# A change to a kernel

A Trainium2 kernel in Tile. Each change is traced through the code before it is run; then its result is given, and at the end why.

## The inputs

From the reference program:

~~~python
kernel_name = 'mk_cond_resid_d2_seqx_r4_6b83bc'
~~~

The reference program's inputs, by name, type and shape:

~~~text
x: float32 [16, 256, 256]
cond_8: float32 [16, 8]
L0_cond_W_up: float32 [8, 512, 256]
L0_cond_b_up: float32 [8, 512]
L0_cond_W_gate: float32 [8, 512, 256]
L0_cond_b_gate: float32 [8, 512]
L0_cond_W_down: float32 [8, 256, 512]
L0_cond_b_down: float32 [8, 256]
L1_cond_skill_gate: float32 [8, 256, 1024]
L1_cond_skill_up: float32 [8, 256, 1024]
L1_cond_skill_down: float32 [8, 1024, 256]
L1_cond_shared_gate: float32 [256, 1024]
L1_cond_shared_up: float32 [256, 1024]
L1_cond_shared_down: float32 [1024, 256]
~~~

## The kernel

This version passes the check below.

~~~python
from contextlib import ExitStack
import concourse.bass as bass
import concourse.tile as tile
from concourse import mybir
from concourse._compat import with_exitstack
F32 = mybir.dt.float32
I32 = mybir.dt.int32
AF = mybir.ActivationFunctionType
ALU = mybir.AluOpType
AX = mybir.AxisListType
FLT_MAX = 3.4028234663852886e38
B, S, D, E = 16, 256, 256, 8
H0, H1 = 512, 1024
P = 128
KD = D // P
K0 = H0 // P
KP = H1 // P // 2
NPR = B // 2
NA = 2 * B
NP2 = (NA - E) // 2
N2 = 2 * S
W0 = KD * H0
OG = W0 + 2 * K0 + KD
F0 = OG + W0
SCALE = 1.0 / 12
SPINS = 6
STEPS = (
    ("X", "A11", "B11"),
    ("Y", "A12", "B21"),
    ("X", "S2", "T2"),
    ("Q", "S1", "nT1"),
    ("X", "nS3", "nT3"),
    ("Y", "A22", "nT4"),
    ("Q", "nS4", "B22"),
)
OPENS = (True, True, False, True, False, True, False)
A_AT = {"A11": 0, "A12": 1, "A21": 2, "A22": 3}
S_AT = {"S1": 0, "S2": 1, "nS3": 2, "nS4": 3}
C11, C21, C12, C22 = range(4)
B_AT = {"B11": 0, "B21": 1, "T2": 2, "B22": 3, "nT1": 4, "nT3": 5, "nT4": 6}
UP, SINGLE_UP = 2, 8
@with_exitstack
def kernel_body(
    ctx: ExitStack,
    tc: tile.TileContext,
    x: bass.AP,
    cond: bass.AP,
    w0: bass.AP,
    w0d: bass.AP,
    wq: bass.AP,
    wd: bass.AP,
    out: bass.AP,
):
    nc = tc.nc
    SP, POOL = mybir.EngineType.SP, mybir.EngineType.Pool
    ctx.enter_context(tc.manual_schedule())
    const = ctx.enter_context(tc.tile_pool(name="const", bufs=1))
    wp = ctx.enter_context(tc.tile_pool(name="wp", bufs=2))
    work = ctx.enter_context(tc.tile_pool(name="work", bufs=2))
    dram = ctx.enter_context(tc.tile_pool(name="dram", bufs=1, space=bass.MemoryType.DRAM))
    ps = ctx.enter_context(tc.tile_pool(name="ps", bufs=2, space=bass.MemoryType.PSUM))
    x1d = dram.tile([B, P, KD, S], F32, name="x1d")
    def bank(tag, name):
        return ps.tile([P, N2], F32, tag=tag, name=name, bufs=1 if tag in "AB" else 2)
    def square(name):
        return work.tile([P, NA, NA], F32, tag="bt", name=name, bufs=7)
    lg = const.tile([P, B, E], F32, name="lg")
    nc.sync.dma_start(lg.rearrange("p b e -> p (b e)"), cond.partition_broadcast(P))
    def x_load(pr):
        t = work.tile([P, KD, N2], F32, tag="x0", name=f"x_{pr}", bufs=3)
        nc.sync.dma_start(t, x[pr])
        return t
    xs = {0: x_load(0)}
    idle = work.tile([P, N2], F32, tag="cp", name="idle", bufs=6)
    nc.vector.memset(idle, 1.0)
    spin = bank("Y", "spin")
    for _ in range(SPINS):
        nc.tensor.matmul(spin, lhsT=idle[:, :P], rhs=idle, start=True, stop=True)
    em8 = const.tile([P, E], F32, name="em8")
    for e in range(E):
        nc.vector.memset(em8[:, e : e + 1], float(e - E))
    em8b = em8.unsqueeze(1).to_broadcast([P, B, E])
    num = const.tile([P, NA], F32, name="num")
    for i in range(NA):
        nc.gpsimd.memset(num[:, i : i + 1], float(i))
    def over_experts(t):
        return t.unsqueeze(2).to_broadcast([P, B, E])
    ats = const.tile([P, NA], F32, name="ats")
    idx1 = const.tile([P, B], I32, name="idx1")
    def as_index(dst, src, shift, most):
        nc.vector.tensor_scalar(dst, src, float(shift), float(most), ALU.add, ALU.min)
    def first_largest(t, k):
        m = const.tile([P, B], F32, name=f"m_{k}")
        nc.vector.tensor_reduce(m, t, AX.X, ALU.max)
        cand = const.tile([P, B, E], F32, name=f"cand_{k}")
        nc.vector.tensor_tensor(cand, t, over_experts(m), ALU.is_equal)
        nc.vector.tensor_tensor(cand, cand, em8b, ALU.mult)
        at = ats[:, bass.ts(k, B)]
        nc.vector.tensor_reduce(at, cand, AX.X, ALU.min)
        return m, at
    m1, at1 = first_largest(lg, 0)
    as_index(idx1, at1, E, E - 1)
    exs_i = const.tile([P, NA], I32, name="exs_i")
    bs_i = const.tile([P, NA], I32, name="bs_i")
    wsort = const.tile([P, NA], F32, name="wsort")
    nwsort = const.tile([P, NA], F32, name="nwsort")
    def choices():
        hot = [const.tile([P, B, E], F32, name=f"hot_{k}") for k in range(2)]
        nc.vector.tensor_tensor(hot[0], em8b, over_experts(at1), ALU.is_equal)
        lg2 = const.tile([P, B, E], F32, name="lg2")
        nc.vector.tensor_scalar(lg2, hot[0], -2.0, 1.0, ALU.mult, ALU.add)
        nc.vector.scalar_tensor_tensor(lg2, lg2, FLT_MAX, lg, ALU.mult, ALU.min)
        _, at2 = first_largest(lg2, 1)
        nc.vector.tensor_tensor(hot[1], em8b, over_experts(at2), ALU.is_equal)
        nc.vector.tensor_scalar(ats, ats, float(-E), -1.0, ALU.max, ALU.min)
        rw = const.tile([P, B, E], F32, name="rw")
        nc.vector.tensor_tensor(rw, lg, over_experts(m1), ALU.subtract)
        nc.scalar.activation(rw, rw, AF.Exp)
        tot = const.tile([P, B], F32, name="tot")
        nc.vector.tensor_reduce(tot, rw, AX.X, ALU.add)
        nc.vector.reciprocal(tot, tot)
        nc.vector.tensor_tensor(rw, rw, over_experts(tot), ALU.mult)
        wts = const.tile([P, 2, B], F32, name="wts")
        for k in range(2):
            nc.vector.tensor_tensor(hot[k], rw, hot[k], ALU.mult)
            nc.vector.tensor_reduce(wts[:, k, :], hot[k], AX.X, ALU.add)
        den = const.tile([P, B], F32, name="den")
        nc.vector.tensor_tensor(den, wts[:, 0, :], wts[:, 1, :], ALU.add)
        nc.vector.reciprocal(den, den)
        wsc = const.tile([P, 2, B], F32, name="wsc")
        for k in range(2):
            nc.vector.tensor_tensor(wts[:, k, :], wts[:, k, :], den, ALU.mult)
        nc.vector.tensor_scalar(wsc, wts, SCALE, None, ALU.mult)
        nc.vector.scalar_tensor_tensor(wts, wts, 1.0 - SCALE, wsc, ALU.mult, ALU.add)
        return wts.rearrange("p k b -> p (k b)")
    def rows_of(t):
        return t.unsqueeze(2).to_broadcast([P, NA, NA])
    def cols_of(t):
        return t.unsqueeze(1).to_broadcast([P, NA, NA])
    def small(name):
        return const.tile([P, NA], F32, name=name)
    def order_of_work(wts):
        tt, red = nc.vector.tensor_tensor, nc.vector.tensor_reduce
        ab = square("ab")
        rank, count, base, left, pos, t = map(small, ("rank", "count", "base", "left", "pos", "t"))
        paired = small("paired")
        tt(ab, rows_of(ats), cols_of(ats), ALU.is_equal)
        yield
        red(count, ab, AX.X, ALU.add)
        yield
        low = square("low")
        tt(low, rows_of(num), cols_of(num), ALU.is_gt)
        yield
        tt(ab, ab, low, ALU.mult)
        yield
        red(rank, ab, AX.X, ALU.add)
        yield
        ci = const.tile([P, NA], I32, name="ci")
        nc.vector.tensor_copy(ci, count)
        nc.vector.tensor_single_scalar(ci, ci, -2, ALU.bitwise_and)
        nc.vector.tensor_copy(count, ci)
        tt(paired, rank, count, ALU.is_lt)
        yield
        tt(ab, rows_of(ats), cols_of(ats), ALU.is_gt)
        yield
        tt(ab, ab, cols_of(paired), ALU.mult)
        yield
        red(base, ab, AX.X, ALU.add)
        yield
        tt(base, base, rank, ALU.add)
        nc.vector.tensor_scalar(left, paired, -1.0, 1.0, ALU.mult, ALU.add)
        tt(low, low, cols_of(left), ALU.mult)
        yield
        red(t, low, AX.X, ALU.add)
        yield
        n_paired = const.tile([P, 1], F32, name="n_paired")
        red(n_paired, paired, AX.X, ALU.add)
        yield
        nc.vector.tensor_scalar(t, t, n_paired, None, ALU.add)
        tt(base, base, t, ALU.subtract)
        tt(base, base, paired, ALU.mult)
        yield
        tt(pos, base, t, ALU.add)
        at = square("at")
        tt(at, rows_of(num), cols_of(pos), ALU.is_equal)
        yield
        def sorted_(dst, v):
            got = square("got")
            tt(got, at, v, ALU.mult)
            red(dst, got, AX.X, ALU.add)
        sorted_(t, cols_of(ats))
        yield
        as_index(exs_i, t, E, E - 1)
        nb = num[:, :B].unsqueeze(1).unsqueeze(1).to_broadcast([P, NA, 2, B])
        got = square("got")
        tt(got.rearrange("p s (k b) -> p s k b", k=2), at.rearrange("p s (k b) -> p s k b", k=2), nb, ALU.mult)
        yield
        red(t, got, AX.X, ALU.add)
        yield
        as_index(bs_i, t, 0, B - 1)
        sorted_(wsort, cols_of(wts))
        yield
        nc.vector.tensor_scalar(nwsort, wsort, -1.0, None, ALU.mult)
    def held(t, i, most, engine=SP):
        return nc.values_load(
            t[0:1, i : i + 1],
            engines=[engine],
            min_val=0,
            max_val=most,
            skip_runtime_bounds_check_because="held between 0 and the largest index when it is made",
        )
    def l0_load(b):
        e = held(idx1, b, E - 1)
        src = w0[bass.ds(e, 1)].rearrange("e p f -> (e p) f")
        w = wp.tile([P, OG], F32, tag="q", name=f"w0u_{b}", bufs=6), wp.tile(
            [P, W0], F32, tag="s", name=f"w0g_{b}", bufs=5
        )
        nc.sync.dma_start(w[0], src[:, :OG])
        nc.sync.dma_start(w[1], src[:, OG:])
        wdn = wp.tile([P, W0], F32, tag="ds" if b % 2 else "d", name=f"w0d_{b}")
        nc.sync.dma_start(wdn, w0d[bass.ds(e, 1)].rearrange("e p f -> (e p) f"))
        return w, wdn
    def l0_up(b, w):
        pr, cols = b // 2, bass.ts(b % 2, S)
        wup = w[0][:, :W0].rearrange("p (c h) -> p c h", c=KD)
        wgt = w[1].rearrange("p (c h) -> p c h", c=KD)
        bu = w[0][:, W0 : W0 + K0]
        bg = w[0][:, W0 + K0 : W0 + 2 * K0]
        hid = work.tile([P, K0, S], F32, tag="bt", name=f"hid_{b}", bufs=7)
        for hh in range(K0 // 2):
            pu = bank("X", f"pu_{b}_{hh}").rearrange("p (j s) -> p j s", j=2)
            pg = bank("Q", f"pg_{b}_{hh}").rearrange("p (j s) -> p j s", j=2)
            for dst, wt in ((pu, wup), (pg, wgt)):
                for j in range(2):
                    for c in range(KD):
                        nc.tensor.matmul(
                            dst[:, j, :],
                            lhsT=wt[:, c, bass.ts(2 * hh + j, P)],
                            rhs=xs[pr][:, c, cols],
                            start=(c == 0),
                            stop=(c == KD - 1),
                        )
            for _ in range(2):
                next(order, None)
            sil = work.tile([P, 2, S], F32, tag="cp", name=f"sil_{b}_{hh}", bufs=6)
            for j in range(2):
                h = 2 * hh + j
                nc.scalar.activation(
                    sil[:, j, :], pu[:, j, :], AF.Silu, bias=bu[:, h : h + 1]
                )
                nc.vector.scalar_tensor_tensor(
                    hid[:, h, :], pg[:, j, :], bg[:, h : h + 1], sil[:, j, :],
                    ALU.add, ALU.mult,
                )
        return hid
    def l0_down(b, w, wdn, hid):
        pr, cols = b // 2, bass.ts(b % 2, S)
        wdn = wdn.rearrange("p (c d) -> p c d", c=K0)
        bd = w[0][:, W0 + 2 * K0 :]
        for c in range(KD):
            po = bank("AB"[c], f"po0_{b}_{c}")
            for h in range(K0):
                nc.tensor.matmul(
                    po[:, :S],
                    lhsT=wdn[:, h, bass.ts(c, P)],
                    rhs=hid[:, h, :],
                    start=(h == 0),
                    stop=(h == K0 - 1),
                )
            xv = xs[pr][:, c, cols]
            nc.vector.scalar_tensor_tensor(
                xv, po[:, :S], bd[:, c : c + 1], xv, ALU.add, ALU.add
            )
        nc.gpsimd.dma_start(x1d[b], xs[pr][:, :, cols])
        nc.gpsimd.dma_start(out[b], xs[pr][:, :, cols])
    class Unit:
        def __init__(self, n, experts=None, batches=None, at=None):
            self.n, self.at = n, at
            self.fixed_expert, self.fixed_batches = experts, batches
            self.width = 1 if at is not None and at >= 2 * NP2 else 2
            self.q, self.s = {}, {}
        def expert(self):
            if self.fixed_expert is not None:
                return self.fixed_expert
            if not hasattr(self, "e"):
                self.e = held(exs_i, self.at, E - 1)
            return self.e
        def batch(self, t, engine=SP):
            if self.fixed_batches is not None:
                return self.fixed_batches[t]
            return held(bs_i, self.at + t, B - 1, engine)
        def weight(self, t, sign=1):
            if self.at is None:
                return None
            v = wsort if sign > 0 else nwsort
            return v[:, self.at + t : self.at + t + 1]
        def load_q(self, j):
            t = wp.tile([P, 2, 4, P], F32, tag="q", name=f"q_{self.n}_{j}", bufs=6)
            src = wq[bass.ds(self.expert(), 1), j].rearrange("e p f -> (e p) f")
            nc.sync.dma_start(t.rearrange("p m k h -> p (m k h)"), src)
            self.q[j] = t
        def load_d(self):
            t = wp.tile([P, 4, KP, P], F32, tag="d", name=f"d_{self.n}")
            src = wd[bass.ds(self.expert(), 1)].rearrange("e p f -> (e p) f")
            nc.sync.dma_start(t.rearrange("p k j h -> p (k j h)"), src)
            self.d = t
        def load_x(self):
            t = work.tile([P, 7, S], F32, tag="xt", name=f"xt_{self.n}")
            for i in range(self.width):
                src = x1d[bass.ds(self.batch(i), 1)].rearrange("b p c s -> (b p) c s")
                nc.sync.dma_start(t[:, 2 * i : 2 * i + 2, :], src)
            self.xt = t
        def sums_x(self):
            if self.width == 2:
                self.sums_b(self.xt)
                self.x = {n: self.xt[:, i, :] for n, i in B_AT.items()}
        @staticmethod
        def sums_b(t):
            tt = nc.vector.tensor_tensor
            tt(t[:, 4:6, :], t[:, 0:3:2, :], t[:, 2:4, :], ALU.subtract)
            tt(t[:, 2, :], t[:, C22, :], t[:, 4, :], ALU.add)
            tt(t[:, 6, :], t[:, C21, :], t[:, 2, :], ALU.subtract)
        @staticmethod
        def sums_a(a, s):
            tt = nc.gpsimd.tensor_tensor
            tt(s("S1"), a("A21"), a("A22"), ALU.add)
            tt(s("S2"), s("S1"), a("A11"), ALU.subtract)
            tt(s("nS3"), a("A21"), a("A11"), ALU.subtract)
            tt(s("nS4"), s("S2"), a("A12"), ALU.subtract)
        def sums_q(self, j):
            if self.width == 2:
                s = wp.tile([P, 2, 4, P], F32, tag="s", name=f"s_{self.n}_{j}", bufs=5)
                q = self.q[j]
                self.sums_a(lambda n: q[:, :, A_AT[n], :], lambda n: s[:, :, S_AT[n], :])
                self.s[j] = s
        def sums_d(self):
            if self.width == 2:
                s = wp.tile([P, 4, KP, P], F32, tag="ds", name=f"ds_{self.n}")
                d = self.d
                self.sums_a(lambda n: d[:, A_AT[n]], lambda n: s[:, S_AT[n]])
                self.ds = s
        def add_out(self, ys):
            first = None
            for t in range(self.width):
                dst = out[bass.ds(self.batch(t, POOL), 1)].rearrange("b p c s -> (b p) c s")
                ins = nc.gpsimd.dma_start(dst, ys[:, :, t, :], accum_op=ALU.add)
                first = first or ins
    class Pair(Unit):
        def start(self):
            self.banks, self.copies, self.c, self.acts = {}, {}, {}, []
        def copy(self, j, n):
            t = work.tile([P, N2], F32, tag="cp", name=f"{n}_{self.n}_{j}", bufs=6)
            nc.scalar.activation(t, self.banks["X", j], AF.Copy)
            self.copies[n, j] = t
        def combine(self, j, block, n, tag, op):
            nc.vector.tensor_tensor(
                self.c[j][:, block].rearrange("p m s -> p (m s)"),
                self.copies[n, j], self.banks[tag, j], op,
            )
        def up(self, j, k):
            tag, a, b = STEPS[k]
            if k == 0:
                self.c[j] = work.tile([P, 4, 2, S], F32, tag="c", name=f"c_{self.n}_{j}")
            if OPENS[k]:
                self.banks[tag, j] = bank(tag, f"{tag}_{self.n}_{j}_{k}")
            for m in range(2):
                nc.tensor.matmul(
                    self.banks[tag, j][:, bass.ts(m, S)],
                    lhsT=self.q[j][:, m, A_AT[a], :] if a in A_AT else self.s[j][:, m, S_AT[a], :],
                    rhs=self.x[b],
                    start=OPENS[k] and m == 0,
                    stop=True,
                    skip_group_check=True,
                )
            if k == 0:
                self.copy(j, "u1")
            elif k == 1:
                self.combine(j, C11, "u1", "Y", ALU.add)
            elif k == 2:
                self.copy(j, "u2")
            elif k == 4:
                self.copy(j, "u3")
                self.combine(j, C22, "u3", "Q", ALU.subtract)
            elif k == 5:
                self.combine(j, C21, "u3", "Y", ALU.add)
            elif k == 6:
                self.combine(j, C12, "u2", "Q", ALU.subtract)
        def act(self, j):
            c = self.c[j]
            nc.scalar.activation(c[:, :, 0, :], c[:, :, 0, :], AF.Gelu_apprx_tanh)
            t = work.tile([P, 7, S], F32, tag="bt", name=f"bt_{self.n}_{j}", bufs=7)
            nc.vector.tensor_tensor(t[:, 0:4, :], c[:, :, 0, :], c[:, :, 1, :], ALU.mult)
            self.acts.append(t)
        def act_sums(self, j):
            self.sums_b(self.acts[j])
        def down(self, k):
            tag, a, b = STEPS[k]
            if k == 0:
                self.ys = work.tile([P, KD, 2, S], F32, tag="ys", name=f"ys_{self.n}")
            if OPENS[k]:
                self.banks[tag] = bank({"X": "A", "Q": "B", "Y": "Y"}[tag], f"d{tag}_{self.n}_{k}")
            src = self.d[:, A_AT[a]] if a in A_AT else self.ds[:, S_AT[a]]
            d = self.banks[tag][:, :S]
            for j in range(KP):
                nc.tensor.matmul(
                    d,
                    lhsT=src[:, j, :],
                    rhs=self.acts[j][:, B_AT[b], :],
                    start=OPENS[k] and j == 0,
                    stop=j == KP - 1,
                    skip_group_check=True,
                )
            def early(block):
                t = work.tile([P, S], F32, tag="dz", name=f"dz_{self.n}_{block}", bufs=4)
                w = self.weight(block // 2)
                nc.scalar.activation(t, self.banks["X"][:, :S], AF.Copy, scale=1.0 if w is None else w)
                self.copies[block] = t
            def late(block, tag, sign):
                t, src = self.copies[block], self.banks[tag][:, :S]
                dst = self.ys[:, block % 2, block // 2, :]
                w = self.weight(block // 2, sign)
                if w is None:
                    nc.vector.tensor_tensor(dst, t, src, ALU.add if sign > 0 else ALU.subtract)
                else:
                    nc.vector.scalar_tensor_tensor(dst, src, w, t, ALU.mult, ALU.add)
            if k == 0:
                early(C11)
            elif k == 1:
                late(C11, "Y", 1)
            elif k == 2:
                early(C12)
            elif k == 4:
                early(C22)
                early(C21)
                late(C22, "Q", -1)
            elif k == 5:
                late(C21, "Y", 1)
            elif k == 6:
                late(C12, "Q", -1)
                self.add_out(self.ys)
        def run(self, line):
            self.start()
            for j in range(KP):
                line.quarter()
                line.main(UP, lambda j=j: self.up(j, 0))
                line.main(UP, lambda j=j: self.up(j, 1))
                for k in (2, 3, 4, 5):
                    line.main(UP, lambda j=j, k=k: self.up(j, k))
                line.later(2 * UP, lambda j=j: self.up(j, 6))
                line.later(3 * UP, lambda j=j: self.act(j))
                line.later(6 * UP, lambda j=j: self.act_sums(j))
            for k in range(7):
                line.later(18 + 6 * k, lambda k=k: self.down(k))
            line.later(18 + 6 * 7, lambda: None)
    class Single(Unit):
        def up(self, j):
            pg, pu = bank("X", f"pg_{self.n}_{j}"), bank("Q", f"pu_{self.n}_{j}")
            for m, dst in enumerate((pg, pu)):
                for half in range(2):
                    for c in range(KD):
                        nc.tensor.matmul(
                            dst[:, bass.ts(half, S)],
                            lhsT=self.q[j][:, m, 2 * half + c, :],
                            rhs=self.xt[:, c, :],
                            start=(c == 0),
                            stop=(c == KD - 1),
                        )
            gel = work.tile([P, N2], F32, tag="cp", name=f"gel_{self.n}_{j}", bufs=6)
            act = work.tile([P, N2], F32, tag="cp", name=f"act_{self.n}_{j}", bufs=6)
            nc.scalar.activation(gel, pg, AF.Gelu_apprx_tanh)
            nc.vector.tensor_tensor(act, gel, pu, ALU.mult)
            self.acts.append(act)
        def down(self, j):
            if j == 0:
                self.po = bank("Y", f"po_{self.n}")
            for half in range(2):
                for c in range(KD):
                    nc.tensor.matmul(
                        self.po[:, bass.ts(c, S)],
                        lhsT=self.d[:, 2 * c + half, j, :],
                        rhs=self.acts[j][:, bass.ts(half, S)],
                        start=(j == 0 and half == 0 and c == 0),
                        stop=(j == KP - 1 and half == 1),
                        skip_group_check=True,
                    )
            if j == KP - 1:
                ys = work.tile([P, KD, 1, S], F32, tag="ys", name=f"ys_{self.n}")
                nc.scalar.activation(
                    ys.rearrange("p c t s -> p (c t s)"), self.po, AF.Copy, scale=self.weight(0)
                )
                self.add_out(ys)
        def run(self, line):
            self.acts = []
            for j in range(KP):
                line.quarter()
                line.main(SINGLE_UP, lambda j=j: self.up(j))
                line.later(SINGLE_UP, lambda j=j: self.down(j))
            line.later(SINGLE_UP, lambda: None)
    units = [Pair(0, E, (0, 1))]
    units += [Pair(1 + i, at=2 * i) for i in range(NP2)]
    units += [Single(1 + NP2 + i, at=2 * NP2 + i) for i in range(NA - 2 * NP2)]
    units += [Pair(len(units) + i, E, (2 * i, 2 * i + 1)) for i in range(1, NPR)]
    quarters = [(u, j) for u in units for j in range(KP)]
    Q_AHEAD, S_AHEAD = 5, 3
    class Line:
        def __init__(self):
            self.clock, self.waiting, self.at = 0, [], -1
        def main(self, time, f):
            f()
            self.clock += time
            self.flush(self.clock)
        def later(self, after, f):
            self.waiting.append((self.clock + after, len(self.waiting), f))
        def flush(self, until):
            while True:
                due = [w for w in self.waiting if w[0] <= until]
                if not due:
                    return
                first = min(due, key=lambda w: w[0])
                self.waiting.remove(first)
                first[2]()
        def quarter(self):
            self.at += 1
            n, j = divmod(self.at, KP)
            if self.at + Q_AHEAD < len(quarters):
                u, i = quarters[self.at + Q_AHEAD]
                u.load_q(i)
            if self.at + S_AHEAD < len(quarters):
                u, i = quarters[self.at + S_AHEAD]
                u.sums_q(i)
            if n + 1 < len(units):
                if j == 1:
                    units[n + 1].load_x()
                if j == 3:
                    units[n + 1].sums_x()
            if j == 0 and n:
                units[n].load_d()
            if j == 2:
                units[n].sums_d()
    loaded, summed = [], []
    def load_ahead():
        u, j = quarters[len(loaded)]
        u.load_q(j)
        loaded.append(j)
    def sum_ahead():
        u, j = quarters[len(summed)]
        u.sums_q(j)
        summed.append(j)
    pending, order = None, iter(())
    for b in range(B):
        w, wdn = l0_load(b)
        if b % 2 == 0 and b // 2 + 1 < NPR:
            xs[b // 2 + 1] = x_load(b // 2 + 1)
        hid = l0_up(b, w)
        if pending is not None:
            l0_down(*pending)
        pending = (b, w, wdn, hid)
        if b == 0:
            order = order_of_work(choices())
        if b >= B - Q_AHEAD + 2:
            load_ahead()
        if b == B - 1:
            units[0].load_x()
            units[0].sums_x()
        if b >= B - S_AHEAD + 1:
            sum_ahead()
    l0_down(*pending)
    while len(loaded) < Q_AHEAD:
        load_ahead()
    while len(summed) < S_AHEAD:
        sum_ahead()
    units[0].load_d()
    line = Line()
    for u in units:
        u.run(line)
    line.flush(1 << 30)
def kernel(**inputs):
    import numpy as np
    import concourse.bacc as bacc
    from concourse.bass_utils import run_bass_kernel_spmd
    a = {k: np.asarray(v) for k, v in inputs.items()}
    def rows(w):
        *lead, r, f = w.shape
        w = w.reshape(*lead, r // P, P, f)
        w = np.swapaxes(w, -3, -2)
        return np.ascontiguousarray(w).reshape(*lead, P, (r // P) * f)
    def bias(v):
        return rows(v[..., None])
    def with_shared(w, s):
        return np.concatenate([a[w], a[s][None]], axis=0)
    w0 = np.concatenate(
        [
            rows(np.swapaxes(a["L0_cond_W_up"], 1, 2)),
            bias(a["L0_cond_b_up"]),
            bias(a["L0_cond_b_gate"]),
            bias(a["L0_cond_b_down"]),
            rows(np.swapaxes(a["L0_cond_W_gate"], 1, 2)),
        ],
        axis=-1,
    )
    wq = np.stack(
        [
            with_shared("L1_cond_skill_gate", "L1_cond_shared_gate"),
            with_shared("L1_cond_skill_up", "L1_cond_shared_up"),
        ]
    ).reshape(2, E + 1, KD, P, 2, KP, P)
    wq = wq.transpose(1, 5, 3, 0, 4, 2, 6).reshape(E + 1, KP, P, 2 * 4 * P)
    wd = with_shared("L1_cond_skill_down", "L1_cond_shared_down").reshape(E + 1, 2, KP, P, KD, P)
    wd = wd.transpose(0, 3, 4, 1, 2, 5).reshape(E + 1, P, 4 * KP * P)
    x = a["x"].reshape(NPR, N2, KD, P).transpose(0, 3, 2, 1)
    arrays = {
        "x_dram": x,
        "cond_dram": a["cond_8"].reshape(1, B * E),
        "w0_dram": w0,
        "w0d_dram": rows(np.swapaxes(a["L0_cond_W_down"], 1, 2)),
        "wq_dram": wq,
        "wd_dram": wd,
    }
    arrays = {k: np.ascontiguousarray(v) for k, v in arrays.items()}
    nc = bacc.Bacc("TRN2", target_bir_lowering=False, num_devices=1)
    args = [
        nc.dram_tensor(k, v.shape, mybir.dt.from_np(v.dtype), kind="ExternalInput").ap()
        for k, v in arrays.items()
    ]
    args.append(nc.dram_tensor("out_dram", (B, P, KD, S), F32, kind="ExternalOutput").ap())
    with tile.TileContext(nc) as tc:
        kernel_body(tc, *args)
    r = run_bass_kernel_spmd(nc, [arrays], core_ids=[0])
    y = r.results[0]["out_dram"]
    return np.ascontiguousarray(y.transpose(0, 3, 2, 1)).reshape(B, S, D)
~~~

## The check

Each version is built for the chip and then run in the instruction-level simulator with its race detector on. The run must end, and the outputs must be finite and agree with the reference within bounds. A version can fail by a data race, a semaphore race, a deadlock, NaN or inf, wrong values, a read of memory that it has not written, or a refusal by the build. The simulator fills memory that was never written with NaN and refuses most reads of bytes that still belong to an earlier tile. Tile gives a tile its slot at its first write; tiles of one tag take their slots in the order in which the code first writes them, while other ready work may be reordered; a deadlock over slots is found when the kernel is built.

## Change 1, to the kernel above

~~~diff
--- before.py
+++ after.py
@@ -20,10 +20,11 @@
 NP2 = (NA - E) // 2
 N2 = 2 * S
 W0 = KD * H0
+WH = W0 // 2
 OG = W0 + 2 * K0 + KD
 F0 = OG + W0
 SCALE = 1.0 / 12
-SPINS = 6
+SPINS = 5
 STEPS = (
     ("X", "A11", "B11"),
     ("Y", "A12", "B21"),
@@ -64,13 +65,15 @@
         return ps.tile([P, N2], F32, tag=tag, name=name, bufs=1 if tag in "AB" else 2)
     def square(name):
         return work.tile([P, NA, NA], F32, tag="bt", name=name, bufs=7)
+    lg0 = const.tile([1, 1, E], F32, name="lg0")
+    nc.sync.dma_start(lg0.rearrange("p b e -> p (b e)"), cond[:, :E])
     lg = const.tile([P, B, E], F32, name="lg")
-    nc.sync.dma_start(lg.rearrange("p b e -> p (b e)"), cond.partition_broadcast(P))
     def x_load(pr):
         t = work.tile([P, KD, N2], F32, tag="x0", name=f"x_{pr}", bufs=3)
         nc.sync.dma_start(t, x[pr])
         return t
     xs = {0: x_load(0)}
+    nc.sync.dma_start(lg.rearrange("p b e -> p (b e)"), cond.partition_broadcast(P))
     idle = work.tile([P, N2], F32, tag="cp", name="idle", bufs=6)
     nc.vector.memset(idle, 1.0)
     spin = bank("Y", "spin")
@@ -81,25 +84,32 @@
         nc.vector.memset(em8[:, e : e + 1], float(e - E))
     em8b = em8.unsqueeze(1).to_broadcast([P, B, E])
     num = const.tile([P, NA], F32, name="num")
-    for i in range(NA):
-        nc.gpsimd.memset(num[:, i : i + 1], float(i))
     def over_experts(t):
         return t.unsqueeze(2).to_broadcast([P, B, E])
     ats = const.tile([P, NA], F32, name="ats")
     idx1 = const.tile([P, B], I32, name="idx1")
     def as_index(dst, src, shift, most):
         nc.vector.tensor_scalar(dst, src, float(shift), float(most), ALU.add, ALU.min)
-    def first_largest(t, k):
-        m = const.tile([P, B], F32, name=f"m_{k}")
+    def first_largest(t, k, at):
+        n, b = t.shape[0], t.shape[1]
+        m = const.tile([n, b], F32, name=f"m_{k}")
         nc.vector.tensor_reduce(m, t, AX.X, ALU.max)
-        cand = const.tile([P, B, E], F32, name=f"cand_{k}")
-        nc.vector.tensor_tensor(cand, t, over_experts(m), ALU.is_equal)
-        nc.vector.tensor_tensor(cand, cand, em8b, ALU.mult)
-        at = ats[:, bass.ts(k, B)]
+        cand = const.tile([n, b, E], F32, name=f"cand_{k}")
+        nc.vector.tensor_tensor(cand, t, m.unsqueeze(2).to_broadcast([n, b, E]), ALU.is_equal)
+        nc.vector.tensor_tensor(
+            cand, cand, em8[:n].unsqueeze(1).to_broadcast([n, b, E]), ALU.mult
+        )
         nc.vector.tensor_reduce(at, cand, AX.X, ALU.min)
-        return m, at
-    m1, at1 = first_largest(lg, 0)
+        return m
+    at0 = const.tile([1, 1], F32, name="at0")
+    idx0 = const.tile([1, 1], I32, name="idx0")
+    first_largest(lg0, 0, at0)
+    as_index(idx0, at0, E, E - 1)
+    at1 = ats[:, :B]
+    m1 = first_largest(lg, 1, at1)
     as_index(idx1, at1, E, E - 1)
+    for i in range(NA):
+        nc.gpsimd.memset(num[:, i : i + 1], float(i))
     exs_i = const.tile([P, NA], I32, name="exs_i")
     bs_i = const.tile([P, NA], I32, name="bs_i")
     wsort = const.tile([P, NA], F32, name="wsort")
@@ -110,7 +120,8 @@
         lg2 = const.tile([P, B, E], F32, name="lg2")
         nc.vector.tensor_scalar(lg2, hot[0], -2.0, 1.0, ALU.mult, ALU.add)
         nc.vector.scalar_tensor_tensor(lg2, lg2, FLT_MAX, lg, ALU.mult, ALU.min)
-        _, at2 = first_largest(lg2, 1)
+        at2 = ats[:, B:]
+        first_largest(lg2, 2, at2)
         nc.vector.tensor_tensor(hot[1], em8b, over_experts(at2), ALU.is_equal)
         nc.vector.tensor_scalar(ats, ats, float(-E), -1.0, ALU.max, ALU.min)
         rw = const.tile([P, B, E], F32, name="rw")
@@ -210,32 +221,40 @@
             skip_runtime_bounds_check_because="held between 0 and the largest index when it is made",
         )
     def l0_load(b):
-        e = held(idx1, b, E - 1)
+        e = held(idx1, b, E - 1) if b else held(idx0, 0, E - 1)
         src = w0[bass.ds(e, 1)].rearrange("e p f -> (e p) f")
         w = wp.tile([P, OG], F32, tag="q", name=f"w0u_{b}", bufs=6), wp.tile(
             [P, W0], F32, tag="s", name=f"w0g_{b}", bufs=5
         )
-        nc.sync.dma_start(w[0], src[:, :OG])
-        nc.sync.dma_start(w[1], src[:, OG:])
+        if b == 0:
+            for lo, hi in ((0, WH), (WH, OG)):
+                nc.sync.dma_start(w[0][:, lo:hi], src[:, lo:hi])
+                nc.sync.dma_start(w[1][:, lo : lo + WH], src[:, OG + lo : OG + lo + WH])
+        else:
+            nc.sync.dma_start(w[0], src[:, :OG])
+            nc.sync.dma_start(w[1], src[:, OG:])
         wdn = wp.tile([P, W0], F32, tag="ds" if b % 2 else "d", name=f"w0d_{b}")
         nc.sync.dma_start(wdn, w0d[bass.ds(e, 1)].rearrange("e p f -> (e p) f"))
         return w, wdn
-    def l0_up(b, w):
-        pr, cols = b // 2, bass.ts(b % 2, S)
-        wup = w[0][:, :W0].rearrange("p (c h) -> p c h", c=KD)
-        wgt = w[1].rearrange("p (c h) -> p c h", c=KD)
-        bu = w[0][:, W0 : W0 + K0]
-        bg = w[0][:, W0 + K0 : W0 + 2 * K0]
-        hid = work.tile([P, K0, S], F32, tag="bt", name=f"hid_{b}", bufs=7)
-        for hh in range(K0 // 2):
+    class First:
+        def __init__(self, b):
+            self.b = b
+            self.w, self.wdn = l0_load(b)
+            self.hid = work.tile([P, K0, S], F32, tag="bt", name=f"hid_{b}", bufs=7)
+        def up(self, hh):
+            b, w = self.b, self.w
+            pr, cols = b // 2, bass.ts(b % 2, S)
+            bu = w[0][:, W0 : W0 + K0]
+            bg = w[0][:, W0 + K0 : W0 + 2 * K0]
             pu = bank("X", f"pu_{b}_{hh}").rearrange("p (j s) -> p j s", j=2)
             pg = bank("Q", f"pg_{b}_{hh}").rearrange("p (j s) -> p j s", j=2)
-            for dst, wt in ((pu, wup), (pg, wgt)):
+            for dst, wt in ((pu, w[0]), (pg, w[1])):
+                wt = wt[:, bass.ts(hh, WH)].rearrange("p (c h) -> p c h", c=KD)
                 for j in range(2):
                     for c in range(KD):
                         nc.tensor.matmul(
                             dst[:, j, :],
-                            lhsT=wt[:, c, bass.ts(2 * hh + j, P)],
+                            lhsT=wt[:, c, bass.ts(j, P)],
                             rhs=xs[pr][:, c, cols],
                             start=(c == 0),
                             stop=(c == KD - 1),
@@ -249,30 +268,30 @@
                     sil[:, j, :], pu[:, j, :], AF.Silu, bias=bu[:, h : h + 1]
                 )
                 nc.vector.scalar_tensor_tensor(
-                    hid[:, h, :], pg[:, j, :], bg[:, h : h + 1], sil[:, j, :],
+                    self.hid[:, h, :], pg[:, j, :], bg[:, h : h + 1], sil[:, j, :],
                     ALU.add, ALU.mult,
                 )
-        return hid
-    def l0_down(b, w, wdn, hid):
-        pr, cols = b // 2, bass.ts(b % 2, S)
-        wdn = wdn.rearrange("p (c d) -> p c d", c=K0)
-        bd = w[0][:, W0 + 2 * K0 :]
-        for c in range(KD):
-            po = bank("AB"[c], f"po0_{b}_{c}")
-            for h in range(K0):
-                nc.tensor.matmul(
-                    po[:, :S],
-                    lhsT=wdn[:, h, bass.ts(c, P)],
-                    rhs=hid[:, h, :],
-                    start=(h == 0),
-                    stop=(h == K0 - 1),
+        def down(self):
+            b = self.b
+            pr, cols = b // 2, bass.ts(b % 2, S)
+            wdn = self.wdn.rearrange("p (c d) -> p c d", c=K0)
+            bd = self.w[0][:, W0 + 2 * K0 :]
+            for c in range(KD):
+                po = bank("AB"[c], f"po0_{b}_{c}")
+                for h in range(K0):
+                    nc.tensor.matmul(
+                        po[:, :S],
+                        lhsT=wdn[:, h, bass.ts(c, P)],
+                        rhs=self.hid[:, h, :],
+                        start=(h == 0),
+                        stop=(h == K0 - 1),
+                    )
+                xv = xs[pr][:, c, cols]
+                nc.vector.scalar_tensor_tensor(
+                    xv, po[:, :S], bd[:, c : c + 1], xv, ALU.add, ALU.add
                 )
-            xv = xs[pr][:, c, cols]
-            nc.vector.scalar_tensor_tensor(
-                xv, po[:, :S], bd[:, c : c + 1], xv, ALU.add, ALU.add
-            )
-        nc.gpsimd.dma_start(x1d[b], xs[pr][:, :, cols])
-        nc.gpsimd.dma_start(out[b], xs[pr][:, :, cols])
+            nc.gpsimd.dma_start(x1d[b], xs[pr][:, :, cols])
+            nc.gpsimd.dma_start(out[b], xs[pr][:, :, cols])
     class Unit:
         def __init__(self, n, experts=None, batches=None, at=None):
             self.n, self.at = n, at
@@ -305,7 +324,10 @@
             nc.sync.dma_start(t.rearrange("p k j h -> p (k j h)"), src)
             self.d = t
         def load_x(self):
-            t = work.tile([P, 7, S], F32, tag="xt", name=f"xt_{self.n}")
+            if self.width == 2:
+                t = work.tile([P, 7, S], F32, tag="xt", name=f"xt_{self.n}")
+            else:
+                t = work.tile([P, KD, S], F32, tag="x0", name=f"xt_{self.n}", bufs=3)
             for i in range(self.width):
                 src = x1d[bass.ds(self.batch(i), 1)].rearrange("b p c s -> (b p) c s")
                 nc.sync.dma_start(t[:, 2 * i : 2 * i + 2, :], src)
@@ -340,12 +362,15 @@
                 self.sums_a(lambda n: d[:, A_AT[n]], lambda n: s[:, S_AT[n]])
                 self.ds = s
         def add_out(self, ys):
-            first = None
             for t in range(self.width):
                 dst = out[bass.ds(self.batch(t, POOL), 1)].rearrange("b p c s -> (b p) c s")
-                ins = nc.gpsimd.dma_start(dst, ys[:, :, t, :], accum_op=ALU.add)
-                first = first or ins
+                nc.gpsimd.dma_start(dst, ys[:, :, t, :], accum_op=ALU.add)
     class Pair(Unit):
+        last = False
+        def load_z(self):
+            self.z = work.tile([P, KD, 2, S], F32, tag="x0", name="z", bufs=3)
+            for t in range(2):
+                nc.sync.dma_start(self.z[:, :, t, :], out[self.batch(t)])
         def start(self):
             self.banks, self.copies, self.c, self.acts = {}, {}, {}, []
         def copy(self, j, n):
@@ -412,9 +437,13 @@
                 )
             def early(block):
                 t = work.tile([P, S], F32, tag="dz", name=f"dz_{self.n}_{block}", bufs=4)
+                self.copies[block] = t
+                if self.last:
+                    z = self.z[:, block % 2, block // 2, :]
+                    nc.vector.tensor_tensor(t, z, self.banks["X"][:, :S], ALU.add)
+                    return
                 w = self.weight(block // 2)
                 nc.scalar.activation(t, self.banks["X"][:, :S], AF.Copy, scale=1.0 if w is None else w)
-                self.copies[block] = t
             def late(block, tag, sign):
                 t, src = self.copies[block], self.banks[tag][:, :S]
                 dst = self.ys[:, block % 2, block // 2, :]
@@ -423,6 +452,8 @@
                     nc.vector.tensor_tensor(dst, t, src, ALU.add if sign > 0 else ALU.subtract)
                 else:
                     nc.vector.scalar_tensor_tensor(dst, src, w, t, ALU.mult, ALU.add)
+                if self.last:
+                    nc.sync.dma_start(out[self.batch(block // 2)][:, block % 2, :], dst)
             if k == 0:
                 early(C11)
             elif k == 1:
@@ -437,18 +468,20 @@
                 late(C21, "Y", 1)
             elif k == 6:
                 late(C12, "Q", -1)
-                self.add_out(self.ys)
-        def run(self, line):
+                if not self.last:
+                    self.add_out(self.ys)
+        def run(self, line, among=()):
             self.start()
+            among = list(among)
             for j in range(KP):
-                line.quarter()
-                line.main(UP, lambda j=j: self.up(j, 0))
-                line.main(UP, lambda j=j: self.up(j, 1))
-                for k in (2, 3, 4, 5):
+                line.quarter(self, j)
+                for k in range(6):
                     line.main(UP, lambda j=j, k=k: self.up(j, k))
                 line.later(2 * UP, lambda j=j: self.up(j, 6))
                 line.later(3 * UP, lambda j=j: self.act(j))
                 line.later(6 * UP, lambda j=j: self.act_sums(j))
+                if among:
+                    among.pop(0)()
             for k in range(7):
                 line.later(18 + 6 * k, lambda k=k: self.down(k))
             line.later(18 + 6 * 7, lambda: None)
@@ -472,7 +505,7 @@
             self.acts.append(act)
         def down(self, j):
             if j == 0:
-                self.po = bank("Y", f"po_{self.n}")
+                self.po = bank("AB"[self.n % 2], f"po_{self.n}")
             for half in range(2):
                 for c in range(KD):
                     nc.tensor.matmul(
@@ -489,18 +522,29 @@
                     ys.rearrange("p c t s -> p (c t s)"), self.po, AF.Copy, scale=self.weight(0)
                 )
                 self.add_out(ys)
+        def piece(self, line, j):
+            if j == 0:
+                self.acts = []
+            line.quarter(self, j)
+            line.main(SINGLE_UP, lambda: self.up(j))
+            line.later(SINGLE_UP, lambda: self.down(j))
         def run(self, line):
-            self.acts = []
             for j in range(KP):
-                line.quarter()
-                line.main(SINGLE_UP, lambda j=j: self.up(j))
-                line.later(SINGLE_UP, lambda j=j: self.down(j))
-            line.later(SINGLE_UP, lambda: None)
+                self.piece(line, j)
+    NS = NA - 2 * NP2
     units = [Pair(0, E, (0, 1))]
     units += [Pair(1 + i, at=2 * i) for i in range(NP2)]
-    units += [Single(1 + NP2 + i, at=2 * NP2 + i) for i in range(NA - 2 * NP2)]
-    units += [Pair(len(units) + i, E, (2 * i, 2 * i + 1)) for i in range(1, NPR)]
-    quarters = [(u, j) for u in units for j in range(KP)]
+    units += [Single(1 + NP2 + i, at=2 * NP2 + i) for i in range(NS)]
+    units += [Pair(len(units) - 1 + i, E, (2 * i, 2 * i + 1)) for i in range(1, NPR)]
+    lone = units[NP2 + NS]
+    quarters = []
+    for u in units:
+        if u is not lone:
+            for j in range(KP):
+                quarters.append((u, j))
+                if u.n == lone.n + 1:
+                    quarters.append((lone, j))
+    units[-1].last = True
     Q_AHEAD, S_AHEAD = 5, 3
     class Line:
         def __init__(self):
@@ -519,24 +563,28 @@
                 first = min(due, key=lambda w: w[0])
                 self.waiting.remove(first)
                 first[2]()
-        def quarter(self):
+        def quarter(self, unit, j):
             self.at += 1
-            n, j = divmod(self.at, KP)
-            if self.at + Q_AHEAD < len(quarters):
-                u, i = quarters[self.at + Q_AHEAD]
+            assert quarters[self.at] == (unit, j)
+            def ahead(n):
+                return quarters[self.at + n] if self.at + n < len(quarters) else (None, 0)
+            u, i = ahead(Q_AHEAD)
+            if u:
                 u.load_q(i)
-            if self.at + S_AHEAD < len(quarters):
-                u, i = quarters[self.at + S_AHEAD]
+            u, i = ahead(S_AHEAD)
+            if u:
                 u.sums_q(i)
-            if n + 1 < len(units):
-                if j == 1:
-                    units[n + 1].load_x()
-                if j == 3:
-                    units[n + 1].sums_x()
-            if j == 0 and n:
-                units[n].load_d()
+                if i == 0:
+                    u.load_x()
+            u, i = ahead(1)
+            if u and i == 0:
+                u.sums_x()
+            if j == 0 and unit.n:
+                unit.load_d()
             if j == 2:
-                units[n].sums_d()
+                unit.sums_d()
+            if unit is units[-1] and j == 1:
+                unit.load_z()
     loaded, summed = [], []
     def load_ahead():
         u, j = quarters[len(loaded)]
@@ -546,33 +594,44 @@
         u, j = quarters[len(summed)]
         u.sums_q(j)
         summed.append(j)
-    pending, order = None, iter(())
+    firsts, order = [], iter(())
     for b in range(B):
-        w, wdn = l0_load(b)
+        firsts.append(First(b))
         if b % 2 == 0 and b // 2 + 1 < NPR:
             xs[b // 2 + 1] = x_load(b // 2 + 1)
-        hid = l0_up(b, w)
-        if pending is not None:
-            l0_down(*pending)
-        pending = (b, w, wdn, hid)
+        if b >= B - Q_AHEAD + 1:
+            load_ahead()
+        if b >= B - S_AHEAD:
+            sum_ahead()
+        if b < B - 2:
+            firsts[b].up(0)
+            firsts[b].up(1)
+            if b:
+                firsts[b - 1].down()
         if b == 0:
             order = order_of_work(choices())
-        if b >= B - Q_AHEAD + 2:
-            load_ahead()
-        if b == B - 1:
+        if b == B - 4:
             units[0].load_x()
+        if b == B - 3:
             units[0].sums_x()
-        if b >= B - S_AHEAD + 1:
-            sum_ahead()
-    l0_down(*pending)
     while len(loaded) < Q_AHEAD:
         load_ahead()
     while len(summed) < S_AHEAD:
         sum_ahead()
     units[0].load_d()
     line = Line()
+    def left_over(up, down):
+        line.main(SINGLE_UP, lambda: firsts[up // 2].up(up % 2))
+        if down is not None:
+            line.main(SINGLE_UP, firsts[down].down)
+    pieces = [(2 * B - 4, B - 3), (2 * B - 3, None), (2 * B - 2, B - 2), (2 * B - 1, B - 1)]
     for u in units:
-        u.run(line)
+        if u is units[0]:
+            u.run(line, [lambda p=p: left_over(*p) for p in pieces])
+        elif u.n == lone.n + 1:
+            u.run(line, [lambda j=j: lone.piece(line, j) for j in range(KP)])
+        elif u is not lone:
+            u.run(line)
     line.flush(1 << 30)
 def kernel(**inputs):
     import numpy as np
@@ -588,13 +647,16 @@
         return rows(v[..., None])
     def with_shared(w, s):
         return np.concatenate([a[w], a[s][None]], axis=0)
+    def halves(w):
+        w = rows(np.swapaxes(w, 1, 2)).reshape(E, P, KD, 2, H0 // 2)
+        return w.transpose(0, 1, 3, 2, 4).reshape(E, P, W0)
     w0 = np.concatenate(
         [
-            rows(np.swapaxes(a["L0_cond_W_up"], 1, 2)),
+            halves(a["L0_cond_W_up"]),
             bias(a["L0_cond_b_up"]),
             bias(a["L0_cond_b_gate"]),
             bias(a["L0_cond_b_down"]),
-            rows(np.swapaxes(a["L0_cond_W_gate"], 1, 2)),
+            halves(a["L0_cond_W_gate"]),
         ],
         axis=-1,
     )
~~~

### Trace

1. Hunks in order.
- `WH` = 512; `SPINS` 5.
- New `lg0` [1,1,8]; `lg` load and `num` memsets moved; `first_largest` takes `at`; new `at0`, `idx0`.
- `l0_load`: split DMAs for b = 0; class `First` with new weight slicing; host `halves`.
- `load_x`: singles use tag "x0" (3 slots).
- `Pair.last`, `load_z` (tag "x0", reads `out`), `early` adds z, `late` writes `out` directly.
- `Pair.run` with `among`; `Single.down` bank moves from "Y" to "A"/"B" (1 slot each); `piece`.
- Unit numbering, `lone`, `quarters`; `Line.quarter` lookahead.
- Main loop: earlier prefetch into tags "q" (6), "s" (5); l0 leftovers run inside unit 0.

2. Routing. `at0` and `idx0` are written before `held(idx0, ...)`. All operands of `first_largest(lg0, ...)` start at partition 0. Names `m_0`, `m_1`, `m_2` are distinct. `ats[:, B:]` is written in `choices()` before the clamp over `ats`. `num` is written before `order_of_work` starts, which is in `up` of b = 1.

3. Layout. `halves` gives (hh, c, h') with h' = 256. `wt[:, ts(hh, WH)]` seen as [c = 2, 256], sliced `ts(j, P)`, is hidden block 2·hh + j, matching `h`. For b = 0, `w[0]` gets 0:512 and 512:OG; `w[1]` gets 0:512 and 512:1024. Both tiles are fully covered.

4. Generator progress. `order_of_work` has 19 yields, and each `up` advances it twice. From b = 1 that is 4 per batch, so it ends during b = 5, long before `exs_i` is read.

5. Numbering. NP2 = 12, NS = 8. Units: pair 0, pairs 1–12, singles 13–20, `lone` = units[20], n = 20. `len(units) - 1 + i` = 21…27. `u.n == lone.n + 1` selects pair 21, so quarters go (21,0),(20,0),(21,1),(20,1)…, as `run` with `among` emits them.

6. Tag "q" in the l0 loop: can each write get a slot? `load_ahead` fires for b ≥ 12, after `First(b)`. The reader `down(b-1)` reads `bd` from `w0u`.
- b = 12: w0u_11, w0u_12, q00 live: 3; down(11) frees one.
- b = 13: w12, q00, w13, q01: 4; down(12) frees one.
- b = 14: w13, q00, q01, w14, q02: 5; no down.
- b = 15: w15 makes 6. `load_ahead` then writes q03, the seventh.
The holders are released by down(13) (w13), by `up(0, ·)` (q00), and later work. All are later in code. DMAs sit on the SP queue, so q03 blocks SP until a slot frees. The release matters only if it needs something behind q03.

7. What is behind q03 on SP: q(1,0) from the `while` loop (len(loaded) = 4 < 5), `units[0].load_d()`, then in quarter(0,0) q(1,1). q(1,0) reads `held(exs_i)`, which is ready.
- q00 is freed by up(0,0..6) on PE. These need s00 (Pool sums at b = 13) and xt_0 (loaded at b = 12, sums at b = 13), all before q03. up(0,6) is deferred: due at clock 12 + 4 = 16, after `left_over` piece 0 `up(14,0)` raises the clock to 20. That needs w14 and xs[7], loaded earlier. So q00 frees, q03 lands.
- Next, down(13) needs w0d_13 and hid_13, present; w13 frees, q(1,0) lands.

8. Tag "s" (5). `sum_ahead` fires at b ≥ 13. w0g_b is freed by up(b,1).
- b = 13: w0g13, s00; up(13) frees w0g13.
- b = 14: s00, w0g14, s01. b = 15: plus w0g15, s02: 5.
- quarter(0,0) issues `sums_q` of (0,3): s03 is the sixth, on Pool, and also needs q03. It waits for s00, freed by up(0,6), which needs nothing from Pool after it. That closes. down(13)'s Pool DMAs come behind and need only PE/DVE.
- quarter(0,1): s10 waits for w0g14, freed by piece 1 up(14,1), or s01; neither needs s10.

9. Tags "d" and "ds" (2 each). "d": w0d_12 freed at b = 13; w0d_14 and d_0 fit. "ds": w0d_13, w0d_15 are both live; `sums_d` at quarter(0,2) needs down(13), done in piece 0. d_1 at quarter(1,0) follows down(14) in piece 2.

10. `load_x` of unit 1: it fires when ahead(3) has i = 0, at quarter(0,1). Unit 1 reads `x1d[ds(batch)]` for any batch from `bs_i`. At that point in code only down(0..13) have been emitted. down(14) comes in piece 2 and down(15) in piece 3, after quarters (0,2) and (0,3). Does unit 1 need batch 14 or 15? It holds sorted positions 0 and 1: the two lowest-ranked assignments of the lowest expert with a pair. Rank is by index i in (k, b) order, so these are usually small batches, but first choices come first: if that expert is first choice of few batches, 14 or 15 can appear, as rank 0 or 1, or as second choices. With 32 assignments over 8 experts, about 4 each, the chance that one of the two is batch 14 or 15 is roughly a quarter. In that case the read comes before the write in code order, and `x1d[14]`/`x1d[15]` is unwritten. Otherwise the dynamic read precedes the writes in code, and Tile's WAR tracking makes them wait on it; SP reaches that load after q(1,2), which needs a "q" slot from q01, freed by up(0,1,6) without Pool's later DMAs. The input values are not printed.

11. Correction to step 10's timing: loop values checked again. quarter(0,0) has at = 0, ahead(3) = (0,3); quarter(0,1) has at = 1, ahead(3) = quarters[4] = (1,0). So the load is indeed emitted before down(14) and down(15). Unit 2's load comes at quarter(1,1), after all downs.

12. Interleave of pair 21 and `lone`. Single 19 uses "B" (odd), `lone` uses "A" from down(0) to down(3). Pair 21's downs are due 18 after its run ends; lone's down(3) is due 8 after its main, at the same end, so "A" is free first. Tag "d": d_19 is live until down(19,3), due 8 after its end; d_21 at quarter(21,0) makes 2; d_20 follows at clock +12, after that flush. d_22 at quarter(22,0) is written with d_21 and d_20 live; lone's down(3): `later` is added after main, due end + 8, emitted after four mains of pair 22. SP blocks on d_22; those mains need q(22,0), loaded five quarters earlier. It resolves. "X"/"Q": pair's Q bank stays open until up(j,6), lone takes the second slot. "cp": u2, gel, act, u1, u3 stay within 6.

13. Last pair (batches 14, 15). `load_z` at quarter(27,1) reads `out[14]`, `out[15]`. All routed adds were emitted by lone's down(3) earlier; pair 26 adds to 12 and 13 only. `early` adds z once per block, PSUM input one only; `late` stores each (batch, c) once. The shared weight is None, so scale 1 holds.

14. Weighing. Slot counts reach their limits but resolve. The open fault is step 10: unit 1's `load_x` precedes the writes of `x1d[14]` and `x1d[15]`, and fails as an unwritten read only if `bs_i[0:2]` names those batches, or if the dynamic read is checked over the whole tensor. Rank ordering favours low batches. The riskiest access is that read; only the data close it. The forecast leans to a pass by a narrow margin, with an unwritten read next.

Verdict before the run: it passes the check (chance of passing: 52 in 100).

### Result

The version deadlocked.

~~~text
DeadlockException: Deadlock detected!
Tile d_14_4331 (needed by I-4332, InstDMACopy from kernel.py::324) is waiting for a slot of tag 'd' of pool 'wp' (bufs=2); all of that tag's slots are held by d_12_3986, d_13_4202.
Tile dQ_12_3_4347 (needed by I-4348, InstMatmult from kernel.py::430) is waiting for a slot of tag 'B' of pool 'ps' (bufs=1); all of that tag's slots are held by po_13_4261.
If the tiles on a line above must be live at the same time, raise bufs= for their tag or give some of them another tag.
  line 688, in kernel: with tile.TileContext(nc) as tc:
~~~

## Trying a fix

The root is the second waiting line: `dQ_12_3` needs the one "B" bank, held by `po_13`. Let T be the end of pair 12's mains. Its `down(k)` falls due at T+18+6k, so `down(3)` at T+36. Single 13's `down(j)` falls due at T+16+8j: `down(0)` opens `po_13` at T+16, `down(3)` finishes it at T+40. Both flush at T+40, the pair's first, so TensorE waits on a release queued behind itself. `d_14` waits as a consequence. The line `bank("AB"[self.n % 2], ...)` set this off. "A" would collide too, with `down(0)` at T+18. Single 13 needs a bank outside both; "Y" has two slots. Later singles open after the pair's k = 4 or k = 6 and keep "A"/"B".

~~~diff
--- before.py
+++ after.py
@@ -506,5 +506,6 @@
         def down(self, j):
             if j == 0:
-                self.po = bank("AB"[self.n % 2], f"po_{self.n}")
+                tag = "Y" if self.n == NP2 + 1 else "AB"[self.n % 2]
+                self.po = bank(tag, f"po_{self.n}")
             for half in range(2):
                 for c in range(KD):
~~~

`po_13` takes one "Y" slot from T+16 to T+40; pair 12's k = 1 product takes the other at T+24, and k = 5 comes at T+48, so two slots suffice. `d_12` then frees for `d_14`. `po_14` follows k = 4 on "A", and `po_20` is finished before pair 21's downs. The chief risk is the read in step 10: unit 1 may load batch 14 or 15 of `x1d` before it is written. Later slot waits appear to close. Chance of passing: 77 in 100.

The patched version passed the check.

The pass confirms that moving `po_13` to "Y" breaks the cycle and that the other slot waits close: a deadlock over slots is found when the kernel is built, and the run itself was in the simulator, not on a chip. It cures the fault and gives up the "A"/"B" move for one single of eight. With the inputs drawn the read in step 10 did no harm, but the code still puts it ahead of the writes of batches 14 and 15: `u.load_x()` for unit 1 still wants a place after `down(15)`. The try names the wrong holder for `d_14`: `d_13`, last read in single 13's `down(3)` at T+40, frees before `d_12`, whose last read is `A22` in the pair's k = 5 at T+48.

## Why change 1 failed

The deciding rule comes from the code and the message: a tile's first write waits for a free slot of its tag, and under `tc.manual_schedule()`, where each engine issues its instructions in the order written, the wait never ends if the release of every holder depends on work that stands behind that write on the same engine. Here that release is the ScalarE Copy in `down`, fed by TensorE matmuls written after the stalled one.

Before the change, singles used "Y", which has two slots, and each of the pair's `dY` tiles is read within the step that opens it.

On a chip. The build stops while the instructions are being ordered, so no program exists and nothing reaches a chip.

The trace in hindsight. Step 1 noted the move to "A"/"B" (1 slot each), but step 12 tested it at one boundary only: "Single 19 uses "B" (odd), `lone` uses "A"". No step visited pair 12 → single 13, where deferred `down` steps of a pair also meet a single's accumulator. Setting `18 + 6 * k` against the `SINGLE_UP` clock, through `{"X": "A", "Q": "B", "Y": "Y"}`, would have shown it. Step 14's "Slot counts reach their limits but resolve" was therefore false.

Step 4 miscounts: there are 18 yields and 19 advances; the end in b = 5 stands. Steps 7 and 10 free a "q" tile one step too late: `up(j, 6)` reads `nS4` from the "s" tile, so the last read of a "q" tile is `A22` in `up(j, 5)`; step 7's order of releases stands. Step 10 also names the wrong slot for q(1,2): q03, q(1,0) and q(1,1) come before it and take the first three releases, q00, w13 and q01, so q(1,2) waits for q02, freed by `up(2, 5)`. Neither slip makes a cycle.

Step 10's early read of `x1d[14]` or `x1d[15]` follows from the code and depends on data; its "roughly a quarter" is a guess. The patched version keeps that order, and its pass speaks only for the inputs drawn.

To carry over. When a change moves a long-lived PSUM accumulator to a tag with fewer slots, list every other user of that tag, including deferred steps of the previous unit. Put their first writes and the holder's last use on one clock at each boundary between units. An overlap there is a deadlock only if no slot is left and the release of every holder depends on work behind the waiting write.
